# A change to a kernel

A Trainium2 kernel in raw Bass for eight cores. Each change is traced through the code before it is run; then its result is given, and at the end why.

## The inputs

From the reference program:

~~~python
kernel_name = 'mk_sandwich_d1_jaxref_1024_ee0b01'
def setup_inputs(seed: int = 0):
    np.random.seed(seed)
    _w = jnp.asarray
    def _L0_attn_setup():
        import jax, jax.numpy as jnp
        import numpy as np
        DIM = 1024
        def _circ_conv(x, key):
            D = x.shape[-1]
            return jnp.fft.irfft(jnp.fft.rfft(x, axis=-1) * jnp.fft.rfft(key), n=D, axis=-1)
        def _circ_corr(x, key):
            D = x.shape[-1]
            return jnp.fft.irfft(jnp.fft.rfft(x, axis=-1) * jnp.conj(jnp.fft.rfft(key)), n=D, axis=-1)
        key = jax.random.key(seed)
        k0, k1, k2 = jax.random.split(key, 3)
        B, T, D = (4, 2048, DIM)
        x = jax.random.normal(k0, (B, T, D), dtype=jnp.float32)
        bind_key = jax.random.normal(k1, (D,), dtype=jnp.float32) * 0.02
        unbind_key = jax.random.normal(k2, (D,), dtype=jnp.float32) * 0.02
        gate = jnp.ones((1,), dtype=jnp.float32)
        decay = jnp.asarray(0.9, dtype=jnp.float32)
        return {'x': x, 'bind_key': bind_key, 'unbind_key': unbind_key, 'gate': gate, 'decay': decay}
    _L0_attn_in = _L0_attn_setup()
    def _L0_ffn_setup():
        import jax, jax.numpy as jnp
        import numpy as np
        DIM = 1024
        HIDDEN = 3072
        SCALE = 1.0 / 127.0
        def _dequant(w_int, dtype):
            return w_int.astype(dtype) * jnp.asarray(SCALE, dtype)
        key = jax.random.key(seed)
        k_x, k_g, k_u, k_d = jax.random.split(key, 4)
        x = jax.random.normal(k_x, (4, 2048, DIM), dtype=jnp.float32)
        w_gate = jax.random.randint(k_g, (HIDDEN, DIM), -127, 128, dtype=jnp.int32)
        w_up = jax.random.randint(k_u, (HIDDEN, DIM), -127, 128, dtype=jnp.int32)
        w_down = jax.random.randint(k_d, (DIM, HIDDEN), -127, 128, dtype=jnp.int32)
        return {'x': x, 'w_gate': w_gate, 'w_up': w_up, 'w_down': w_down}
    _L0_ffn_in = _L0_ffn_setup()
    _d = {
        "L0_attn_x": _L0_attn_in["x"],
        "L0_attn_bind_key": _L0_attn_in["bind_key"],
        "L0_attn_unbind_key": _L0_attn_in["unbind_key"],
        "L0_attn_gate": _L0_attn_in["gate"],
        "L0_attn_decay": _L0_attn_in["decay"],
        "L0_ffn_w_gate": _L0_ffn_in["w_gate"],
        "L0_ffn_w_up": _L0_ffn_in["w_up"],
        "L0_ffn_w_down": _L0_ffn_in["w_down"],
    }
    _x0 = _d["L0_attn_x"]
    _d["L0_attn_x"] = jax.random.normal(jax.random.fold_in(jax.random.key(seed), 1), (8, 2048, 1024), dtype=_x0.dtype)
    del _x0
    return _d
~~~

## The kernel

This version passes the check below. Parts that the changes do not touch are left out, as marked.

~~~python
import itertools
import numpy as np
from contextlib import ExitStack
import concourse.bass as bass
import concourse.mybir as mybir
from concourse.bass_utils import run_bass_kernel_spmd
F32 = mybir.dt.float32
F16 = mybir.dt.float16
BF16 = mybir.dt.bfloat16
I32 = mybir.dt.int32
AF = mybir.ActivationFunctionType
ALU = mybir.AluOpType
TN = 16
ND = 8
NH = 24
NSLOT = 4
EPS = 1e-5
INV_D = 1.0 / 1024.0
INV127 = 1.0 / 127.0
UPS = INV127 * INV127
SLOTS = [(e, c) for c in range(2) for e in range(NSLOT)] + [(e, c) for e in range(NSLOT, 16) for c in range(2)]
UP_END = {e: max(n for n, (f, c) in enumerate(SLOTS) if f == e) for e in range(16)}
SCAN = {16 + 24 * (ch - 2) + d: (ch, d) for ch in (2, 3) for d in range(ND)}
RETR = {25 + 24 * (t // 4 - 2) + 4 * (t % 4) - (t == 15): t for t in range(8, 16)}
X1 = {s + 2: t for s, t in RETR.items()}
LN2 = {s + 3: t for s, t in RETR.items()}
STAT = {16 + 2 * i: 12 + i for i in range(4)}
# ... lines 28 to 36 stand in the diff
        self.sem, self.step, self.at, self.n, self.counting = sem, step, at, 0, counting
    def up(self, *item):
        self.n += self.step
        self.at[item] = self.n
        return self.sem, self.step
    def __getitem__(self, item):
        item = item if isinstance(item, tuple) else (item,)
        return self.sem, self.at.get(item, self.step) if self.counting else self.at[item]
def build_nc():
    at = {}
    program(at, True)
    return program(at, False)
def wslot(e):
    return e % 4 if e < 12 else e % 3
def wprev(e):
    return max((f for f in range(e) if wslot(f) == wslot(e)), default=None)
def program(at, counting):
    nc = bass.Bass("TRN2", target_bir_lowering=False)
    xin = nc.dram_tensor("xin", [TN, 128, 1024], F32, kind="ExternalInput")
    hki = nc.dram_tensor("hki", [128, 789], F32, kind="ExternalInput")
# ... lines 57 to 71 left out
    def sbuf(name, cols, dt, nbytes, off=None):
        if off is None:
            off = top[0]
            top[0] += (nbytes + 31) // 32 * 32
        return nc.alloc_sbuf_tensor_at(name, [128, cols], dt, offset=off), off
# ... lines 77 to 83 left out
    HOFF = [h0 + 2048 * e for e in range(NH)]
# ... lines 85 to 110 left out
    MA, TA, MB, TB, GF = col("ma"), col("ta"), col("mb"), col("tb"), col("gf")
    assert top[0] <= 229368, top[0]
    LF, _ = sbuf("lf", 512, F32, 2048, HOFF[0])
    CST, _ = sbuf("cst", 256, F16, 512, HOFF[1])
    CSE, _ = sbuf("cse", 384, F16, 768, HOFF[1] + 512)
    HKF, _ = sbuf("hkf", 789, F32, 3156, HOFF[2])
    WARM, _ = sbuf("warm", 512, BF16, 1024, HOFF[5])
    HK, _ = sbuf("hk", 789, BF16, 1578, HOFF[8])
    CSP, _ = sbuf("csp", 512, F16, 1024, HOFF[9])
    WGU.append(sbuf("wgu3", 2048, F16, 4096, HOFF[12])[0])
    XH = [[sbuf(f"xh{c}_{i}", 1024, F16, 2048, HOFF[b + i])[0] for i in range(4)] for c, b in enumerate((20, 12, 20, 20))]
    ZT = [sbuf(f"zt{c}", 4096, BF16, 8192, HOFF[b])[0] for c, b in enumerate((16, 8, 16, 16))]
    XT = [sbuf(f"xt{i}", 1024, F16, 2048, HOFF[14 + i])[0] for i in range(2)]
# ... lines 124 to 127 left out
    JNK = [sbuf(f"jnk{i}", 1024, BF16, 2048, HOFF[6 + i])[0] for i in range(2)]
    JNK.append(sbuf("jnk2", 1024, BF16, 2048, X2SOFF)[0])
    X2S1, _ = sbuf("x2s1", 1024, F16, 2048, HOFF[4])
    X2S2 = [sbuf(f"x2s2{i}", 1024, F16, 2048, WDOFF + 5 * 8192 + 2048 * i)[0] for i in range(2)]
    X2N, _ = sbuf("x2n", 8192, F16, 16384, XOFF[8])
    WP = [[sbuf(f"wp{i}{j}", 2048, F16, 4096, o)[0] for j, o in enumerate(oo)]
          for i, oo in enumerate(((XOFF[0], XOFF[1]), (XOFF[2], XOFF[3]), (XOFF[7], HOFF[22])))]
    WPH, _ = sbuf("wph", 8192, F16, 16384, HOFF[16])
    WS = [[sbuf(f"ws{i}{j}", 1536, F16, 3072, XOFF[4] + 6144 * i + 3072 * j)[0] for j in range(2)] for i in range(2)]
    HALL1, _ = sbuf("hall1", 22 * 1024, F16, 22 * 2048, HOFF[0])
    HTOP, _ = sbuf("htop", 2 * 1024, F16, 2 * 2048, XOFF[2])
    WA = [[sbuf(f"wa{k}{j}", 2048, F16, 4096, o)[0] for j, o in enumerate(oo)]
          for k, oo in ((8, (WDOFF + 4 * 8192, WDOFF + 4 * 8192 + 4096)), (9, (HOFF[20], WOFF[1])),
                        (10, (XOFF[7], HOFF[22])), (11, (WOFF[2], WOFF[0])))]
    TA_ = [sbuf(f"ta{i}", 2048, F16, 4096, XOFF[i])[0] for i in range(4)]
    TS = (dict(zip((5, 6, 7, 4), ((TA_[0], 512, 0), (TA_[1], 512, 0), (TA_[2], 512, 0), (TA_[3], 512, 0)))),
          dict(zip((5, 6, 7, 4), (None, (WGU[0], 512, 0), (WGU[1], 512, 0), (WGU[2], 512, 0)))))
    U2 = [sbuf(f"u2{j}", 512, F32, 2048, o)[0] for j, o in enumerate((GOFF, VOFF[0]))]
    U3 = [sbuf(f"u3{j}", 512, F32, 2048, o)[0] for j, o in enumerate((X2SOFF, VOFF[1]))]
    SILP = SIL + [sbuf(f"silp{i}", 512, F16, 1024, VOFF[1] + 2048 + 1024 * i)[0] for i in range(2)]
    TW1, _ = sbuf("tw1", 6144, F16, 12288, XOFF[12])
    X2TOFF = HOFF[0] - 16384
    TW2 = [sbuf(f"tw2{q}", 2048, F16, 4096, o)[0] for q, o in enumerate((XOFF[15], GOFF + 2048, X2TOFF))]
    TW4, _ = sbuf("tw4", 6144, F16, 12288, X2TOFF + 4096)
    SH = [[sbuf(f"sh{i}{j}", 1536, F16, 3072, o)[0] for j, o in enumerate(oo)]
          for i, oo in enumerate(((XOFF[7], XOFF[6] + 1024, WOFF[2]), (XOFF[0], XOFF[0] + 3072, XOFF[3]),
                                  (XOFF[4], XOFF[4] + 3072, XOFF[4] + 6144)))]
# ... lines 155 to 161 stand in the diff
    PT = ps("pt", 1024, F16)
    SR = [PA[:, 0:512], PA[:, 512:1024], PS[:], PC[:, 0:512], PC[:, 512:1024]]
    RP = [PB, PC]
    sca_in, cst_in, hk_in, cse_in, csp_in, idn_in = (dsig(n) for n in ("sca", "cst", "hk", "cse", "csp", "idn"))
    x_in = [dsig(f"xin{t}") for t in range(TN)]
    w_in = [dsig(f"wg{i}") for i in range(NSLOT)]
    wd_in = [dsig(f"wd{i}") for i in range(6)]
    wp_in = {(hf, s, j): dsig(f"wp{hf}{s}{j}") for hf in range(2) for s in range(3) for j in range(2)}
    spilled = [dsig(f"sp{t}") for t in range(TN)]
    x_back = [dsig(f"rl{t}") for t in range(TN)]
    stored = [dsig(f"st{t}") for t in range(TN)]
    stored_last = dsig("st11b")
    key_done, zf_done, scanned, retrieved, turned = (sig(n) for n in ("key", "zf", "scan", "retr", "turn"))
    gate_done, up_done, block_done, down_done, prod_done = (sig(n) for n in ("gate", "up", "block", "down", "prod"))
    v_const, bn_done, stat_done, zt_v, s8_done, v_half = (sig(n) for n in ("vconst", "bn", "stat", "ztv", "s8", "vhalf"))
    v_done, x1_done, x2t_v, folded, fold_strip = (sig(n) for n in ("v", "x1", "x2tv", "fold", "gfold"))
    h_done, token_sum, part_done, fin_done = (sig(n) for n in ("h", "tsum", "part", "fin"))
    down_sum, h_sum, c_done = (sig(n) for n in ("dsum", "hsum", "cdone"))
    a_const, xh_a, zt_a, sq_done, sqx_done, x2_done, x2t_a = (
# ... lines 181 to 190 left out
    PAIRS = ((8, 9, 10, 11), tuple(range(12)))
    PAIR_BANKS, pair_free, DB, db_free = [{}, {}], {}, [], {}
    ring = ["pc", "pc1", "ps", "pa0", "pa1", "pb0", "pb1"]
    last = {"pc": v_done[15, 1], "pc1": v_done[15, 1], "ps": zt_v[3, 5], "pa0": silu_done[30], "pa1": h_done[30],
            "pb0": silu_done[31], "pb1": h_done[31]}
    for hf in range(2):
        pair_free[hf, "start"] = dict(last)
        for k in PAIRS[hf]:
            a0, b0, c0, a1, c1, b1, spare = ring
            PAIR_BANKS[hf][k] = ((a0, b0, c0), (a1, b1, c1))
            pair_free[hf, k, b0], pair_free[hf, k, b1] = last[b0], last[b1]
            last.update({a0: silu_part[hf, k, 0], b0: silu_part[hf, k, 3], c0: part_done[hf, k, "c12", 0],
# ... lines 203 to 205 left out
        ring = [b1, a1, c1, spare, b0, c0, a0]
        DB.append([dict(a=spare, b=a1, c=b0), dict(a=a0, b=c0, c=b1), dict(a=c1, b=a1, c=spare), dict(a=b0, b=c0, c=a0, d=a1)])
        for j in range(4):
            for n in ("abc", "abcd")[j == 3]:
                db_free[hf, j, n] = last[DB[hf][j][n]]
            last.update({DB[hf][j]["a"]: y_done[8 * hf + j, 0], DB[hf][j]["b"]: y_done[8 * hf + 4 + j, 0],
                         DB[hf][j]["c"]: y_done[8 * hf + j, 1]})
    BK = {"pa0": PA[:, 0:512], "pa1": PA[:, 512:1024], "pb0": PB[:, 0:512], "pb1": PB[:, 512:1024],
          "pc": PC[:, 0:512], "pc1": PC[:, 512:1024], "ps": PS[:]}
    GU = ((PA, "pa0", "pa1"), (PB, "pb0", "pb1"))
    x2t3 = X2T[:].rearrange("p (d t) -> p d t", d=ND)
    pt3 = PT[:].rearrange("p (d t) -> p d t", d=ND)
    zt3 = ZT[0][:].rearrange("p (d t) -> p d t", d=ND)
    def x2_buf(t):
        return X2S2[t % 2] if t >= 8 else X2S1 if t % 2 else X2S
    def hcol(hf, f, col, n):
        ten, f = (HTOP, f - 22) if hf and f >= 22 else ((HALL, HALL1)[hf], f)
        return ten[:, 1024 * f + col:1024 * f + col + n]
    def x2n(c, d, i=None):
        if i is None:
            return X2N[:].rearrange("p (i c d t) -> p i c d t", c=2, d=ND, t=128)[:, :, c, d, :]
        o = 2048 * i + 1024 * c + 128 * d
        return X2N[:, o:o + 512].rearrange("p (d t) -> p d t", d=4)
    def tw(p, q):
        if p in (1, 2, 3, 7):
            row, c = {1: (0, 0), 2: (1, 0), 3: (1, 512), 7: (0, 512)}[p]
            return WD[:].rearrange("p (k r c) -> p k r c", r=2, c=1024)[:, 4 * q:4 * q + 4, row, c:c + 512]
# ... lines 233 to 244 stand in the diff
            if wait:
                e.wait_ge(*wait)
            for sg in range(4):
                i = e.matmul(bank[:, 128 * sg:512], XH[ch][sg][:, 128 * d:128 * d + 128], L[:, 0:512 - 128 * sg],
                             start=(sg == 0), stop=(sg == 3), skip_group_check=True)
            i.then_inc(*scanned.up(ch, d))
        def key_products(fc):
            if fc == 0:
                e.wait_ge(*v_const["hk"])
            for a in range(ND):
                i = e.matmul(PC[:, 512 * fc:512 * fc + 512], HK[:, 135 * fc + a:135 * fc + a + 128],
                             HK[:, 270 + a:270 + a + 512], start=(a == 0), stop=(a == ND - 1))
            i.then_inc(*key_done.up(fc))
        def scan_first():
            e.wait_ge(*v_const["l"])
            e.wait_ge(*xh_a[0])
            e.wait_ge(*xh_p[0])
            for d in range(ND):
                i = e.matmul(PA[:, 128 * d:128 * d + 128], XH[0][0][:, 128 * d:128 * d + 128], L[:, 0:128],
                             start=True, stop=True)
            i.then_inc(*zf_done.up())
        def scan_next(d, wait, first=False):
            if wait:
                e.wait_ge(*wait)
            if first:
                e.wait_ge(*a_const["l2"])
            for sg in range(4):
                if first and sg:
# ... lines 273 to 278 left out
        def retrieve(t, fc, wait=None):
# ... lines 280 to 283 left out
            for a in range(ND):
                if fc == 0 and t == 0 and a in (0, 4):
                    e.wait_ge(*(zt_v["first"] if a == 0 else zt_a["first"]))
# ... lines 287 to 305 left out
        def turn(t, *waits):
# ... lines 307 to 311 left out
            i.then_inc(*turned.up(t))
        def gate_up(n, half):
# ... lines 314 to 317 left out
            if n == 0 and half == 0:
                e.wait_ge(*x2t_a[0])
                e.wait_ge(*x2t_v[3])
            if n == 4 and half == 0:
                e.wait_ge(*x2t_v[6])
                e.wait_ge(*x2t_a[7])
# ... lines 324 to 341 left out
        scan_next(0, zt_v["first"], first=True)
        scan_next(2, None)
        scan_next(1, zt_a["first"])
# ... lines 345 to 368 left out
        turn(1, x2t_a[0])
# ... lines 370 to 389 left out
        for s in range(16, 64):
# ... lines 391 to 401 left out
            if s in RETR:
                retrieve_folded(RETR[s])
            if s in TURN:
                turn(TURN[s], x2t_a[TURN[s] - 1])
        def block(hf, k, m, p, key, first, last):
# ... lines 407 to 415 left out
            for d in range(4):
                w = S[:, col + 128 * d:col + 128 * d + 128] if raw is None else wcol(hf, k, raw[0], 1024 * m + raw[1] + 128 * d, 128)
                i = e.matmul(BK[key], w, moving(d), start=(first and d == 0), stop=(last and d == 3), skip_group_check=True)
# ... lines 419 to 459 left out
        def product(hf, j, p, key, first, last, lo=0, hi=512, ks=range(NH // 2)):
            for k in ks:
# ... lines 462 to 470 left out
                i = e.matmul(BK[key][:, 0:256] if lo else BK[key][:, 0:hi], w, tw(p, k // 4)[:, k % 4, lo:hi],
                             start=(first and k == 0), stop=(last and k == NH // 2 - 1), skip_group_check=True)
            if ks[-1] == NH // 2 - 1:
                i.then_inc(*prod_done.up(hf, j, p, lo))
        def p1(hf, j, ks=range(12)):
# ... lines 476 to 479 left out
        def p2(hf, j, ks=range(12)):
# ... lines 481 to 515 left out
        def down(hf):
            half = range(6), range(6, 12)
            p1(hf, 0); p1(hf, 1); p2(hf, 0); p5(hf, 0); p6(hf, 0); p2(hf, 1, half[0]); p7(hf, 0); p2(hf, 1, half[1]); p4(hf, 0); p3(hf, 0)
            p5(hf, 1); p6(hf, 1); p1(hf, 2); p7(hf, 1); p2(hf, 2); p4(hf, 1); p3(hf, 1)
            p5(hf, 2); p6(hf, 2); p1(hf, 3, half[0]); p7(hf, 2); p1(hf, 3, half[1]); p4(hf, 2); p3(hf, 2)
            p5(hf, 3); p6(hf, 3); p2(hf, 3, half[0]); p7(hf, 3); p2(hf, 3, half[1]); p4(hf, 3); p3(hf, 3)
        free.update(pc=v_done[15, 1], pc1=v_done[15, 1], ps=zt_v[3, 5],
                    pa0=silu_done[30], pa1=h_done[30], pb0=silu_done[31], pb1=h_done[31])
        for k in PAIRS[0]:
            pair(0, k)
            if k in (8, 9):
                turn(6 + k, x2t_a[5 + k])
        down(0)
# ... lines 529 to 531 left out
        down(1)
    def vector_program(e):
# ... lines 534 to 561 left out
        def x2t_out(t):
            e.wait_ge(*turned[t])
            e.tensor_copy(x2t3[:, :, 128 * t:128 * t + 128], pt3).then_inc(*x2t_v.up(t))
# ... lines 565 to 595 left out
        def token_sums(hf, i, last=False):
            def blk(r, c):
                return x2n(c, 4 * r, i) if hf else x2t3[:, 4 * r:4 * r + 4, 512 * c + 128 * i:512 * c + 128 * i + 128]
            def tv(p):
                if hf == 1 and p == 5:
                    return blk(0, 1)
                return TS[hf][p][0][:].rearrange("p (d t) -> p d t", d=4)[:, :, 128 * i:128 * i + 128]
            if last:
                e.tensor_tensor(tv(4), blk(1, 0), tv(6), ALU.subtract).then_inc(*token_sum.up(hf, i, 4))
                return
            e.tensor_tensor(tv(7), blk(1, 1), blk(0, 1), ALU.subtract).then_inc(*token_sum.up(hf, i, 1))
            e.wait_ge(*token_sum[hf, i, 1])
            e.tensor_tensor(tv(5), blk(0, 1), blk(0, 0), ALU.subtract).then_inc(*token_sum.up(hf, i, 2))
            e.wait_ge(*token_sum[hf, i, 2])
            e.tensor_tensor(tv(6), blk(1, 1), tv(5), ALU.subtract).then_inc(*token_sum.up(hf, i, 3))
            e.wait_ge(*token_sum[hf, i, 3])
            if hf == 0:
                e.tensor_tensor(tv(4), blk(1, 0), tv(6), ALU.subtract).then_inc(*token_sum.up(hf, i, 4))
# ... lines 614 to 622 left out
        e.tensor_copy(zt3[:, 0:4, 0:128], PA[:].rearrange("p (d t) -> p d t", d=ND)[:, 0:4, :]).then_inc(*zt_v.up("first"))
# ... lines 624 to 660 left out
        x2t_out(1)
# ... lines 662 to 665 left out
        x2t_out(2)
        x1_add(4)
        x2t_out(3)
# ... lines 669 to 674 left out
        x2t_out(4)
        h_out(0)
        x2t_out(5)
        x2t_out(6)
# ... lines 679 to 689 left out
        for s in range(16, 64):
# ... lines 691 to 702 left out
            if s in RETR:
                v_folded(RETR[s])
            if s in STAT:
                stats(STAT[s])
            if s in FOLD:
                fold(FOLD[s])
            if s in TSUM:
                if s == 41:
                    for t in range(4):
                        e.wait_ge(*spilled[t][0])
                token_sums(0, TSUM[s])
        def part(hf, k, name, m, dst, bank, src):
            e.tensor_tensor(dst, BK[bank], src[:], ALU.add).then_inc(*part_done.up(hf, k, name, m))
        def h_part(hf, k, i, r, c, src):
            e.wait_ge(*silu_part[hf, k, i])
            e.scalar_tensor_tensor(hcol(hf, 2 * k + r, 512 * c, 512), SILP[i][:], UPS, src,
                                   ALU.mult, ALU.mult).then_inc(*part_done.up(hf, k, "h", i))
        def pair(hf, k):
            (a0, b0, c0), (a1, b1, c1) = PAIR_BANKS[hf][k]
            e.wait_ge(*block_done[hf, k, 1, 2])
# ... lines 723 to 731 stand in the diff
            part(hf, k, "c22", 0, U3[0][:], c0, U3[0])
            e.wait_ge(*pair_copy[hf, k, "u3", 1])
            part(hf, k, "c22", 1, U3[1][:], c1, U3[1])
            e.wait_ge(*part_done[hf, k, "c22", 1])
            h_part(hf, k, 1, 1, 1, U3[1][:])
            e.wait_ge(*block_done[hf, k, 0, 3])
            part(hf, k, "c12", 0, U2[0][:], c0, U2[0])
            e.wait_ge(*block_done[hf, k, 1, 4])
            h_part(hf, k, 3, 1, 0, BK[b1])
            e.wait_ge(*block_done[hf, k, 1, 3])
            part(hf, k, "c12", 1, BK[c1], c1, U2[1])
            e.wait_ge(*part_done[hf, k, "c12", 1])
            h_part(hf, k, 2, 0, 1, BK[c1])
        def add_back(t, cols=((0, 1024),)):
            for i, (lo, hi) in enumerate(cols):
                e.wait_ge(*y_done[t, i if len(cols) > 1 else 1])
                if i == 0:
# ... lines 749 to 755 stand in the diff
        def down_weight_sums(p, q):
            if p == 5:
                for i in (2 * q, 2 * q + 1):
                    e.wait_ge(*wd_in[i][0])
                if q == 0:
                    for t in range(12, 16):
                        e.wait_ge(*x2_done[t])
                        e.wait_ge(*spilled[t][0])
                e.tensor_tensor(tw(5, q), tw(7, q), tw(1, q), ALU.subtract).then_inc(*down_sum.up(5, q))
            elif p == 6:
                e.wait_ge(*down_sum[5, q])
                if q == 1:
                    e.wait_ge(*turned[15])
                if q == 2:
                    e.wait_ge(*block_done[0, 11, 1, 3])
                e.tensor_tensor(tw(6, q), tw(3, q), tw(5, q), ALU.subtract).then_inc(*down_sum.up(6, q))
            elif p == 7:
                e.wait_ge(*down_sum[5, q])
                e.tensor_tensor(tw(7, q), tw(3, q), tw(7, q), ALU.subtract).then_inc(*down_sum.up(7, q))
# ... lines 775 to 778 left out
        def h_sums(hf, j, part, which):
            if part == 0:
                if hf:
                    src = HALL1[:].rearrange("p (k r c) -> p k r c", r=2, c=1024)
                else:
                    src = HALL[:].rearrange("p (k r c) -> p k r c", r=2, c=1024)[:, 0:11, :, :]
                a11, a12, a21, a22 = (src[:, :, r, c + 128 * j:c + 128 * j + 128] for c in (0, 512) for r in range(2))
                sums = [SH[hf * (1 + j % 2)][i][:, 0:1408].rearrange("p (k c) -> p k c", c=128) for i in range(3)]
                e.wait_ge(*part_done[hf, 10, "h", 2])
            else:
                a11, a12, a21, a22 = (hcol(hf, 22 + r, c + 128 * j, 128) for c in (0, 512) for r in range(2))
                sums = [SH[hf * (1 + j % 2)][i][:, 1408:1536] for i in range(3)]
                e.wait_ge(*part_done[hf, 11, "h", 2])
            for i in which:
                if i == 1:
                    if hf == 0:
                        e.wait_ge(*(prod_done[0, j - 1, 5, 0] if j else block_done[0, 10, 1, 3]))
                    else:
                        e.wait_ge(*(prod_done[1, j - 2, 3, 0] if j > 1 else block_done[1, 10 + j, 1, 3]))
                    e.tensor_tensor(sums[0], a21, a22, ALU.add).then_inc(*h_sum.up(hf, j, part, 1))
                elif i == 2:
                    e.wait_ge(*h_sum[hf, j, part, 1])
                    if hf == 0:
                        e.wait_ge(*(prod_done[0, j - 1, 6, 0] if j else block_done[0, 11, 1, 3]))
                    e.tensor_tensor(sums[1], sums[0], a11, ALU.subtract).then_inc(*h_sum.up(hf, j, part, 2))
                elif i == 3:
                    e.wait_ge(*h_sum[hf, j, part, 1])
                    e.tensor_tensor(a21, a11, a21, ALU.subtract).then_inc(*h_sum.up(hf, j, part, 3))
                else:
                    e.wait_ge(*h_sum[hf, j, part, 2])
                    if hf == 0:
                        e.wait_ge(*(prod_done[0, j - 1, 3, 0] if j else block_done[0, 11, 1, 3]))
                    e.tensor_tensor(sums[2], a12, sums[1], ALU.subtract).then_inc(*h_sum.up(hf, j, part, 4))
        def row_stats(hf, j, t, i, n, src):
            s = STA[:, 12 * j + (48 if t % 8 >= 4 else 0):][:, 0:6 * n]
            e.bn_stats(s[:, 6 * i:6 * i + 6], src).then_inc(*bn_done.up("y", t, i))
            if i == n - 1:
                e.wait_ge(*bn_done["y", t, i])
                e.bn_aggr(MV[:, 2 * t:2 * t + 2], s).then_inc(*stat_done.up("y", t))
        def tile_pair(hf, j):
# ... lines 819 to 827 stand in the diff
                row_stats(hf, 0, ta, 1, 4, a[:, 256:512])
            else:
                row_stats(hf, j, ta, 0, 2, a)
            e.wait_ge(*down_copy[hf, j, "u3"])
            e.tensor_tensor(U3[0][:], c, U3[0][:], ALU.add).then_inc(*c_done.up(hf, j, "c22"))
            e.wait_ge(*c_done[hf, j, "c22"])
            if last:
                d = BK[DB[hf][j]["d"]][:, 0:256]
                e.tensor_tensor(c[:, 0:256], c[:, 0:256], U2[0][:, 0:256], ALU.add).then_inc(*c_done.up(hf, j, "c", 0))
                e.wait_ge(*db_free[hf, j, "d"])
# ... lines 838 to 853 stand in the diff
                e.wait_ge(*prod_done[hf, j, 3, 256])
                row_stats(hf, 0, ta, 3, 4, d)
            else:
# ... lines 857 to 864 stand in the diff
            add_back(ta, ((0, 512), (512, 768), (768, 1024)) if last else ((0, 1024),))
        for k in PAIRS[0]:
            if k == 10:
                down_weight_sums(5, 0); down_weight_sums(6, 0)
            if k == 11:
                down_weight_sums(5, 1); down_weight_sums(6, 1)
                h_sums(0, 0, 0, (1, 3))
            pair(0, k)
        h_sums(0, 0, 1, (1,))
        h_sums(0, 0, 0, (2,))
        h_sums(0, 0, 1, (2, 3))
        down_weight_sums(5, 2); down_weight_sums(6, 2)
        for q in range(3):
            down_weight_sums(7, q)
        for q in range(3):
# ... lines 880 to 892 stand in the diff
            pair(1, k)
        h_sums(1, 0, 1, (1, 2, 3, 4))
        for j in range(4):
            tile_pair(1, j)
    def scalar_program(e):
        def xhat(t, lo=0, hi=1024):
            e.wait_ge(*rows["nb1", t])
            dst = XH[t // 4][t % 4] if t < 8 else XT[t % 2]
            e.activation(dst[:, lo:hi], X[t][:, lo:hi], AF.Identity, bias=NB1[:, t:t + 1],
                         scale=R1[:, t:t + 1]).then_inc(*xh_a.up(t))
        def gate_strip(fc):
            e.wait_ge(*key_done[fc])
            e.activation(G[:, 512 * fc:512 * fc + 512], PC[:, 512 * fc:512 * fc + 512], AF.Identity, bias=0.0,
                         scale=SCA[:, 1:2]).then_inc(*a_const.up("g", fc))
        def next_out(d):
            e.wait_ge(*scanned[0, d])
            e.activation(ZT[0][:, 512 * d + 128:512 * d + 512], SR[d % 5][:, 0:384], AF.Identity, bias=0.0,
                         scale=1.0).then_inc(*zt_a.up(0, d))
        def square(t):
# ... lines 912 to 918 left out
        def square_x(t):
            e.wait_ge(*x1_done[t])
            j = next(turns) if t < 8 else 2
            if junk_last[j]:
                e.wait_ge(*junk_last[j])
            e.activation(JNK[j][:], X[t][:], AF.Square, bias=MV[:, 2 * t:2 * t + 1], scale=-1.0,
                         accum_out=SQX[:, t:t + 1]).then_inc(*sqx_done.up(t))
            junk_last[j] = sqx_done[t]
        turns = itertools.cycle((0, 1))
        junk_last = [None, None, None]
        def x2_scale(t, *waits):
            e.wait_ge(*rows["nb3", t])
            for w in waits:
                e.wait_ge(*w)
            e.activation(x2_buf(t)[:], X[t][:], AF.Identity, bias=NB3[:, t:t + 1],
                         scale=R3[:, t:t + 1]).then_inc(*x2_done.up(t))
        def x2t_out(t):
            e.wait_ge(*turned[t])
            if t < 8:
                dst = x2t3[:, :, 128 * t:128 * t + 128]
            else:
                o = 2048 * (t % 4) + 1024 * (t // 4 - 2)
                dst = X2N[:, o:o + 1024].rearrange("p (d t) -> p d t", d=ND)
                e.wait_ge(*spilled[8 + t % 4][0])
            e.activation(dst, pt3, AF.Identity, bias=0.0, scale=1.0).then_inc(*x2t_a.up(t))
# ... lines 944 to 963 left out
        e.activation(zt3[:, 4:8, 0:128], PA[:].rearrange("p (d t) -> p d t", d=ND)[:, 4:8, :], AF.Identity, bias=0.0,
                     scale=1.0).then_inc(*zt_a.up("first"))
# ... lines 966 to 982 left out
        square_x(0)
        square(2)
        x2_scale(0)
        square_x(1)
        x2t_out(0)
        square(3)
        x2_scale(1)
        square_x(2)
        square_x(3)
        x2_scale(2, turned[0])
        square(5)
        x2_scale(3, turned[1])
        square(4)
        square_x(5)
        e.wait_ge(*v_const["z"])
        e.activation(ONCE[:], NHF[:], AF.Silu, bias=Z[:], scale=1.0)
        square_x(4)
        x2_scale(5, turned[3])
        square(6)
        x2_scale(4, turned[2])
        square(7)
        silu(0)
        square_x(6)
        square_x(7)
        x2_scale(6, turned[4])
        silu(1)
        x2_scale(7, turned[5])
        silu(2)
        x2t_out(7)
# ... lines 1012 to 1023 left out
        for s in range(16, 64):
            if s % 2 == 0:
                silu(s // 2)
            if s in LN2 and s < 63:
                square_x(LN2[s])
            if s in X2:
                if X2[s] == 8:
                    e.wait_ge(*fold_strip["diff"])
                x2_scale(X2[s], *([turned[X2[s] - 2]] if X2[s] >= 10 else []))
            if s in X2T2:
                x2t_out(X2T2[s])
            if s in RETR:
                if s == 25:
                    e.wait_ge(*turned[6])
                square(RETR[s])
        def pair(hf, k):
            (a0, b0, c0), (a1, b1, c1) = PAIR_BANKS[hf][k]
            first = k == PAIRS[hf][0]
            def copy(name, m, dst, bank):
                e.activation(dst, BK[bank], AF.Identity, bias=0.0, scale=1.0).then_inc(*pair_copy.up(hf, k, name, m))
            def seed(m, a, b):
                e.wait_ge(*block_done[hf, k, m, 1])
                e.wait_ge(*pair_free[hf, k, b])
                copy("p1", m, BK[b], a)
            def silu_of(i, src):
                if not first:
                    e.wait_ge(*part_done[hf, k - 1, "h", i])
                elif hf == 0 and i < 2:
                    e.wait_ge(*h_done[30 + i])
                elif hf == 1:
# ... lines 1054 to 1065 stand in the diff
                    e.wait_ge(*(part_done[hf, k - 1, "c12", 1] if m else silu_part[hf, k - 1, 2]))
                elif m == 1:
                    e.wait_ge(*(fin_done[7, 0] if hf else x1_done[14]))
                else:
                    e.wait_ge(*(c_done[0, 3, "c", 0] if hf else zt_v[3, 5]))
                copy("u2", m, U2[m][:], b)
            e.wait_ge(*block_done[hf, k, 0, 2])
            silu_of(0, BK[a0])
            for m, b in ((0, b0), (1, b1)):
                e.wait_ge(*block_done[hf, k, m, 7])
                if not first:
                    e.wait_ge(*(part_done[hf, k - 1, "h", 1] if m else silu_part[hf, k - 1, 1]))
                elif m == 1:
                    e.wait_ge(*(fin_done[3, 0] if hf else x1_done[15]))
# ... lines 1080 to 1089 stand in the diff
            e.activation(dst, src, AF.Identity, bias=0.0, scale=1.0).then_inc(*down_copy.up(hf, j, name))
        def seed_down(hf, j):
            e.wait_ge(*prod_done[hf, j, 1, 0])
            e.wait_ge(*db_free[hf, j, "b"])
            copy("p1", hf, j, BK[DB[hf][j]["b"]], BK[DB[hf][j]["a"]])
        def keep_u2(hf, j):
            e.wait_ge(*prod_done[hf, j, 6, 0])
            e.wait_ge(*(c_done[hf, j - 1, "c", 0] if j else silu_part[hf, 11, 2]))
            copy("u2", hf, j, U2[0][:], BK[DB[hf][j]["b"]])
        def keep_u3(hf, j):
            e.wait_ge(*prod_done[hf, j, 7, 0])
            e.wait_ge(*(y_done[8 * hf + 3 + j, 1] if j else silu_part[hf, 11, 1]))
            copy("u3", hf, j, U3[0][:], BK[DB[hf][j]["b"]])
        def scale_row(hf, j, t):
            a, b, c = (BK[DB[hf][j][n]] for n in "abc")
            e.wait_ge(*rows["r1y", t])
            e.wait_ge(*(fin_done[t - 1, 0] if j else part_done[hf, 11, "h", 2]))
            pieces = [(0, 512, b), (512, 1024, U3[0][:])] if t % 8 >= 4 else [(0, 512, a), (512, 1024, c)]
            if t == 11:
                pieces[1:] = [(512, 768, c[:, 0:256]), (768, 1024, BK[DB[hf][j]["d"]][:, 0:256])]
            for i, (lo, hi, src) in enumerate(pieces):
                e.activation(V[t % 8 < 4][:, lo:hi], src, AF.Identity, bias=0.0, scale=R1[:, t:t + 1]).then_inc(*y_done.up(t, i))
        def down(hf):
            ta, tb = 8 * hf, 8 * hf + 4
            seed_down(hf, 0); seed_down(hf, 1)
# ... lines 1115 to 1130 stand in the diff
        down(1)
        e.wait_ge(*fin_done[11, 2])
        e.dma_start(out=out[11, :, 768:1024], in_=xr(11, 768, 1024)).then_inc(*stored_last.up(0))
    def gpsimd_program(e):
        def row(name, t, dst, src, s1, s2, op0, op1):
            e.tensor_scalar(dst[:, t:t + 1], src, s1, s2, op0, op1).then_inc(*rows.up(name, t))
        def power(name, t, dst):
            e.wait_ge(*rows[name + "a", t])
            e.tensor_tensor(dst[:, t:t + 1], dst[:, t:t + 1], NHF[:], ALU.pow).then_inc(*rows.up(name, t))
        def ln1_rows(t):
            e.wait_ge(*stat_done[t])
            row("r1a", t, R1, MV[:, 2 * t + 1:2 * t + 2], EPS, 1.0, ALU.add, ALU.mult)
            power("r1", t, R1)
            e.wait_ge(*rows["r1", t])
            row("nb1", t, NB1, MV[:, 2 * t:2 * t + 1], R1[:, t:t + 1], -1.0, ALU.mult, ALU.mult)
        def xhat(t, lo=0, hi=1024):
            e.wait_ge(*rows["nb1", t])
            dst = XH[t // 4][t % 4] if t < 8 else XT[t % 2]
            e.tensor_scalar(dst[:, lo:hi], X[t][:, lo:hi], R1[:, t:t + 1], NB1[:, t:t + 1], ALU.mult,
# ... lines 1150 to 1154 left out
        def lna_first(t):
# ... lines 1156 to 1159 left out
            row("ta", t, TA, MA[:, t:t + 1], MA[:, t:t + 1], EPS, ALU.mult, ALU.subtract)
        def lna_last(t):
            e.wait_ge(*sq_done[t])
            e.wait_ge(*rows["ta", t])
            row("r2a", t, R2, SQV[:, t:t + 1], INV_D, TA[:, t:t + 1], ALU.mult, ALU.subtract)
            power("r2", t, R2)
        def ln2_first(t):
# ... lines 1167 to 1169 left out
            row("tb", t, TB, MB[:, t:t + 1], MB[:, t:t + 1], EPS, ALU.mult, ALU.subtract)
        def ln2_last(t):
            e.wait_ge(*sqx_done[t])
            e.wait_ge(*rows["tb", t])
# ... lines 1174 to 1187 left out
        def load_pair(hf, k, j, *waits):
            for w in waits:
                e.wait_ge(*w)
            if hf and k >= 3 and j == 0:
                e.wait_ge(*block_done[1, k - 3, 1, 3])
            if (hf, k) == (1, 2):
                dst = WPH[:].rearrange("p (b c) -> p b c", c=1024)[:, 4 * j:4 * j + 4, 0:512]
                src = wgu[2 * k + j, :, :].rearrange("p (b c) -> p b c", c=512)
            else:
                dst, src = (WP[k % 3] if hf else WA[k - 8])[j][:], wgu[2 * k + j, :, :]
            e.dma_start(out=dst, in_=src).then_inc(*wp_in[hf, k % 3, j].up(hf, k))
# ... lines 1199 to 1269 left out
        for s in range(16, 64):
# ... lines 1271 to 1281 left out
            if s in RETR:
                t = RETR[s]
# ... lines 1284 to 1290 left out
            if s == 29:
                load_pair(0, 8, 0, fold_strip["gm"])
                load_pair(0, 8, 1)
# ... lines 1294 to 1297 left out
            if s == 53:
                load_pair(0, 9, 0, scanned[3, 7])
            if s == 55:
                load_pair(0, 9, 1, up_done[UP_END[13]])
            if s == 61:
                load_pair(0, 10, 0, spilled[7][0])
                load_pair(0, 10, 1)
            if s == 63:
                load_pair(0, 11, 0, up_done[UP_END[14]])
                load_pair(0, 11, 1, up_done[UP_END[15]])
# ... lines 1308 to 1310 left out
        weight_sums(0, 10, 1)
        load_wd(4)
        weight_sums(0, 11, 0)
        weight_sums(0, 11, 1)
        e.wait_ge(*turned[15])
        load_wd(5)
        def down(t):
            e.wait_ge(*stat_done["y", t])
            row("r1ya", t, R1, MV[:, 2 * t + 1:2 * t + 2], EPS, 1.0, ALU.add, ALU.mult)
            power("r1y", t, R1)
            e.wait_ge(*rows["r1y", t])
            row("gf", t, GF, MV[:, 2 * t:2 * t + 1], R1[:, t:t + 1], NC2[:, t:t + 1], ALU.mult, ALU.add)
        down(4); down(0); down(5)
        load_pair(1, 0, 0, stored[4][0], stored[0][0])
        load_pair(1, 0, 1)
        down(1); down(6)
        load_pair(1, 1, 0, stored[5][0], stored[1][0])
        load_pair(1, 1, 1)
        down(2)
# ... lines 1330 to 1338 stand in the diff
            if k + 3 < NH // 2:
                load_pair(1, k + 3, 0, *([prod_done[0, 3, 4, 0]] if k == 2 else []))
                load_pair(1, k + 3, 1)
            if k + 2 < NH // 2:
                weight_sums(1, k + 2, 0)
                weight_sums(1, k + 2, 1)
        for t in ORD_OUT[1]:
            down(t)
    def sync_program(e):
        for t in range(TN):
            if t >= 5:
                e.wait_ge(*x_in[t - 5][0])
            elif t == 2:
                e.wait_ge(*x_in[0][0])
            e.dma_start(out=X[t][:], in_=xin[t, :, :]).then_inc(*x_in[t].up(0))
            if t == 0:
                e.dma_start(out=HKF[:], in_=hki[:, :]).then_inc(*hk_in.up(0))
            if t == 1:
                e.dma_start(out=CSE[:], in_=csei[:, :]).then_inc(*cse_in.up(0))
            if t == 3:
                e.dma_start(out=CSP[:], in_=cspi[:, :]).then_inc(*csp_in.up(0))
                e.dma_start(out=IDN[:], in_=idni[:, :]).then_inc(*idn_in.up(0))
        for t in range(TN):
            e.wait_ge(*x1_done[t])
# ... lines 1363 to 1366 left out
        def store(t):
            for j, (lo, hi) in enumerate(((0, 512), (512, 768)) if t == 11 else ((0, 1024),)):
                e.wait_ge(*fin_done[t, j])
                dst = out[t, :, lo:hi] if t == 11 else dram3(t, out)
                e.dma_start(out=dst, in_=xr(t, lo, hi)).then_inc(*stored[t].up(j))
# ... lines 1372 to 1376 left out
        e.wait_ge(*prod_done[0, 1, 4, 0])
# ... lines 1378 to 1386 left out
        for t in range(TN):
            e.wait_ge(*stored[t][1 if t == 11 else 0])
# ... lines 1389 to 1442 left out
~~~

## The check

Each version is built for the chip and then run in the instruction-level simulator with its race detector on. The run must end, and the outputs must be finite and agree with the reference within bounds. A version can fail by a data race, a semaphore race, a deadlock, NaN or inf, wrong values, a read of memory that it has not written, or a refusal by the build. The simulator fills memory that was never written with NaN and refuses most reads of bytes that still belong to an earlier tile. The race detector takes semaphore waits and drains, with what follows from them, as order. Queue order serves between TensorE's matmuls and transposes, except in the row-tile case below; on another engine it does not order a compute instruction's write after an earlier compute instruction's read, whatever the distance. It also counts as data races, when nothing orders them, two engines on one PSUM bank and 32-partition quadrant, reads included; two matmuls from different row tiles of one tiling mode into one bank and quadrant; and two Pool instructions in which different Q7 cores both read or both write the same 16 partitions, the cores being counted from each operand's start partition. A wait on an engine's compute instruction covers its earlier compute instructions. Most reads of SBUF or PSUM bytes last written under another tensor's name are refused, padding included.

## Change 1, to the kernel above

~~~diff
--- before.py
+++ after.py
@@ -28,9 +28,9 @@
 XHAT = {24 + 4 * i: 12 + i for i in range(4)}
 FOLD = {26 + 4 * i: 12 + i for i in range(4)}
 TSUM = {41 + 2 * i: i for i in range(4)}
-X2 = {s + 4: t for s, t in RETR.items() if s + 4 < 64}
-TURN = {s + 7: t for s, t in RETR.items() if s + 7 < 64}
-X2T2 = {s + 8: t for s, t in RETR.items() if s + 8 < 64}
+X2 = {s + 4: t for s, t in RETR.items() if t < 14}
+TURN = {s + 7: t for s, t in RETR.items() if t < 14}
+X2T2 = {s + 8: t for s, t in RETR.items() if t < 13}
 ORD_OUT = [tuple(t for j in range(4) for t in (8 * hf + 4 + j, 8 * hf + j)) for hf in range(2)]
 class Sig:
     def __init__(self, sem, step, at, counting):
@@ -155,7 +155,8 @@
     XR = [None] * TN
     for t, o in zip(ORD_OUT[0][0:4] + ORD_OUT[1], XOFF[0:4] + XOFF[8:12] + WOFF + [XOFF[7]]):
         XR[t] = sbuf(f"xr{t}", 1024, F32, 4096, o)[0]
-    HR = [sbuf(f"hr{i}", 4096, F32, 16384, HOFF[8 * i])[0] for i in range(2)]
+    HR = [sbuf(f"hr{i}", 4096, F32, 16384, HOFF[8 * i])[0] for i in range(3)]
+    HRP = {6: (0, 0), 2: (1, 256), 7: (1, 0), 3: (2, 256)}
     ps = lambda n, cols, dt: es.enter_context(nc.psum_tensor(n, [128, cols], dt))
     PA, PB, PC = ps("pa", 1024, F32), ps("pb", 1024, F32), ps("pc", 1024, F32)
     PS = ps("psc", 512, F32)
@@ -233,12 +234,12 @@
         ten, o = (TW1, 2048 * q) if p == 5 else (TW2[q], 0) if p == 6 else (TW4, 2048 * q)
         return ten[:, o:o + 2048].rearrange("p (k c) -> p k c", c=512)
     def xr(t, lo=0, hi=1024):
-        if t in (6, 2, 7, 3):
-            o = 256 * (t in (6, 2))
-            return HR[t < 4][:].rearrange("p (b c) -> p b c", c=512)[:, :, o:o + 128]
+        if t in HRP:
+            i, o = HRP[t]
+            return HR[i][:].rearrange("p (b c) -> p b c", c=512)[:, :, o:o + 128]
         return XR[t][:, lo:hi]
     def dram3(t, ap):
-        return ap[t, :, :].rearrange("p (b c) -> p b c", c=128) if t in (6, 2, 7, 3) else ap[t, :, :]
+        return ap[t, :, :].rearrange("p (b c) -> p b c", c=128) if t in HRP else ap[t, :, :]
     def tensor_program(e):
         free = {}
         def scan_group(ch, d, bank, wait):
@@ -723,9 +724,10 @@
             if hf == 1 and k == 0:
                 e.wait_ge(*prod_done[0, 3, 4, 0])
                 e.wait_ge(*stored[6][0])
-                e.wait_ge(*stored[7][0])
             if hf == 1 and k == 4:
                 e.wait_ge(*stored[2][0])
+                e.wait_ge(*stored[7][0])
+            if hf == 1 and k == 8:
                 e.wait_ge(*stored[3][0])
             h_part(hf, k, 0, 0, 0, BK[a1])
             e.wait_ge(*pair_copy[hf, k, "u3", 0])
@@ -749,7 +751,7 @@
                     e.wait_ge(*rows["gf", t])
                     e.wait_ge(*x_back[t][0])
                 v = V[t % 8 < 4][:, lo:hi]
-                if t in (6, 2, 7, 3):
+                if t in HRP:
                     v = v.rearrange("p (b c) -> p b c", c=128)
                 e.scalar_tensor_tensor(xr(t, lo, hi), v, GF[:, t:t + 1], xr(t, lo, hi),
                                        ALU.subtract, ALU.add).then_inc(*fin_done.up(t, i))
@@ -819,9 +821,6 @@
             a, b, c = (BK[DB[hf][j][n]] for n in "abc")
             ta, tb = 8 * hf + j, 8 * hf + 4 + j
             last = (hf, j) == (1, 3)
-            if hf and not last and j < 3:
-                h_sums(1, j + 1, 0, (1, 2, 3, 4))
-                h_sums(1, j + 1, 1, (1, 2, 3, 4))
             e.wait_ge(*prod_done[hf, j, 2, 0])
             if last:
                 row_stats(hf, 0, ta, 0, 4, a[:, 0:256])
@@ -838,16 +837,16 @@
                 e.tensor_tensor(d, c[:, 256:512], U2[0][:, 256:512], ALU.add).then_inc(*c_done.up(hf, j, "c", 1))
             else:
                 e.tensor_tensor(c, c, U2[0][:], ALU.add).then_inc(*c_done.up(hf, j, "c", 0))
-            more = hf == 0 and j < 3
+            more = j < 3
             if more:
-                h_sums(0, j + 1, 0, (1,))
-                h_sums(0, j + 1, 1, (1,))
+                h_sums(hf, j + 1, 0, (1,))
+                h_sums(hf, j + 1, 1, (1,))
             row_stats(hf, j, tb, 0, 2, U3[0][:])
             e.wait_ge(*prod_done[hf, j, 4, 0])
             row_stats(hf, j, tb, 1, 2, b)
             if more:
-                h_sums(0, j + 1, 0, (2, 3))
-                h_sums(0, j + 1, 1, (2, 3))
+                h_sums(hf, j + 1, 0, (2, 3))
+                h_sums(hf, j + 1, 1, (2, 3))
             e.wait_ge(*prod_done[hf, j, 3, 0])
             if last:
                 row_stats(hf, 0, ta, 2, 4, c[:, 0:256])
@@ -857,8 +856,11 @@
                 row_stats(hf, j, ta, 1, 2, c)
             add_back(tb)
             if more:
-                h_sums(0, j + 1, 0, (4,))
-                h_sums(0, j + 1, 1, (4,))
+                h_sums(hf, j + 1, 0, (4,))
+                h_sums(hf, j + 1, 1, (4,))
+            if hf == 0 and j < 2:
+                for i in (2 * j, 2 * j + 1):
+                    token_sums(1, i)
             if (hf, j) == (0, 3):
                 for i in range(4):
                     token_sums(1, i, last=True)
@@ -880,13 +882,9 @@
             down_weight_sums(4, q)
         h_sums(0, 0, 0, (4,))
         h_sums(0, 0, 1, (4,))
+        e.wait_ge(*x2t_a[15])
         for j in range(4):
             tile_pair(0, j)
-            if j in (0, 1):
-                for i in (2 * j, 2 * j + 1):
-                    if i == 0:
-                        e.wait_ge(*x2t_a[15])
-                    token_sums(1, i)
         for k in PAIRS[1]:
             if k == 11:
                 h_sums(1, 0, 0, (1, 2, 3, 4))
@@ -1054,12 +1052,13 @@
                     e.wait_ge(*(part_done[0, 11, "h", i] if i < 2 else fin_done[3, 0]))
                 e.activation(SILP[i][:], src, AF.Silu, bias=Z[:], scale=INV127).then_inc(*silu_part.up(hf, k, i))
             seed(0, a0, b0)
-            if first:
-                if hf:
-                    scale_row(0, 3, 3)
-                else:
-                    square_x(15)
+            if first and hf:
+                scale_row(0, 3, 7)
+            elif first:
+                square_x(15)
             seed(1, a1, b1)
+            if first and hf:
+                scale_row(0, 3, 3)
             for m, b in ((0, b0), (1, b1)):
                 e.wait_ge(*block_done[hf, k, m, 6])
                 if not first:
@@ -1080,10 +1079,14 @@
                 else:
                     e.wait_ge(*(y_done[7, 1] if hf else sqx_done[15]))
                 copy("u3", m, U3[m][:], b)
+            if hf == 0 and k < 11:
+                x2t_out(5 + k)
             e.wait_ge(*part_done[hf, k, "c22", 0])
             silu_of(1, U3[0][:])
             e.wait_ge(*block_done[hf, k, 0, 4])
             silu_of(3, BK[b0])
+            if hf == 0 and k < 10:
+                x2_scale(6 + k, turned[4 + k])
             e.wait_ge(*part_done[hf, k, "c12", 0])
             silu_of(2, U2[0][:])
         def copy(name, hf, j, dst, src):
@@ -1115,16 +1118,11 @@
             keep_u2(hf, 0); keep_u3(hf, 0); scale_row(hf, 0, tb)
             keep_u2(hf, 1); scale_row(hf, 0, ta); seed_down(hf, 2); keep_u3(hf, 1); scale_row(hf, 1, tb + 1)
             keep_u2(hf, 2); scale_row(hf, 1, ta + 1); keep_u3(hf, 2); seed_down(hf, 3); scale_row(hf, 2, tb + 2)
-            keep_u2(hf, 3); scale_row(hf, 2, ta + 2); keep_u3(hf, 3); scale_row(hf, 3, tb + 3)
+            keep_u2(hf, 3); scale_row(hf, 2, ta + 2); keep_u3(hf, 3)
             if hf:
-                scale_row(hf, 3, ta + 3)
+                scale_row(hf, 3, tb + 3); scale_row(hf, 3, ta + 3)
         for k in PAIRS[0]:
             pair(0, k)
-            if k == 8:
-                x2t_out(14)
-                x2_scale(15, turned[13])
-            if k == 9:
-                x2t_out(15)
         down(0)
         for k in PAIRS[1]:
             pair(1, k)
@@ -1330,9 +1328,9 @@
         weight_sums(1, 0, 0)
         weight_sums(1, 0, 1)
         down(7)
+        down(3)
         load_pair(1, 2, 0, prod_done[0, 3, 4, 0])
         load_pair(1, 2, 1)
-        down(3)
         weight_sums(1, 1, 0, prod_done[0, 3, 6, 0], h_sum[0, 3, 1, 4])
         weight_sums(1, 1, 1)
         for k in range(NH // 2):
~~~

### Trace

1. Hunks in order.
 - X2, TURN and X2T2 are filtered by t instead of by s.
 - HR gains a third tile at HOFF[16]. HRP maps 6→(0,0), 2→(1,256), 7→(1,0), 3→(2,256), and `xr`, `dram3` and `add_back` follow it.
 - Vector `pair`: `stored[7]` moves from k=0 to k=4 and `stored[3]` from k=4 to k=8.
 - `tile_pair`: half 1's `h_sums` move to the interleaved places, and `token_sums(1,i)` move in before `add_back(ta)`. The wait on `x2t_a[15]` moves ahead of the loop.
 - Scalar `pair`: `scale_row(0,3,7)` moves in after `seed(0)` and `scale_row(0,3,3)` after `seed(1)`. x2t_out(13..15) and x2_scale(14,15) move in too.
 - Pool: `down(3)` goes ahead of `load_pair(1,2,…)`.

2. Tables. RETR gives t=8..15 at s=25, 29, 33, 37, 49, 53, 57, 60. X2 loses t=14 (s=61). TURN is unchanged (t=13 at 60). X2T2 loses t=13 (s=61). The new scalar pair gives k=8: x2t_out(13), x2_scale(14, turned[12]); k=9: x2t_out(14), x2_scale(15, turned[13]); k=10: x2t_out(15). Each tile still appears once.

3. Can the transposes deadlock? Tensor runs `turn(14, x2t_a[13])` after pair 8 and `turn(15, x2t_a[14])` after pair 9. x2t_out(13) needs turned[13], from s=60. x2_scale(14) sits inside scalar pair 8, behind waits on that pair's own blocks and parts, so turn(14) can follow. x2t_out(14) in pair 9 and x2t_out(15) in pair 10 follow likewise. PT is rewritten only after the x2t_a waits, and X2S2[t%2] only after turned[12] or turned[13]. No cycle.

4. X[14] is now read later. TW1 covers XOFF[12..14] and TW2[0] covers XOFF[15]. `down_weight_sums(5,0)` waits `x2_done[t]` for 12..15 before its first write. x2_done[15] comes from scalar pair 9, and the vector engine waits for it at k=10, after its own pair 9. `down_weight_sums(6,1)` waits turned[15] at k=11, and tensor issues that turn after pair 9. Ordered and reachable.

5. `token_sums(1,i)`: these write WGU[1], X2N in place and WGU[0], and read X2N. `e.wait_ge(*x2t_a[15])` before the loop covers X2N, and that increment comes in scalar pair 10. Weights of pair 11 that share WOFF[0] were consumed before the prod_done waits earlier in `tile_pair`. Only vector order changes, and each sum waits on its predecessor.

6. Half 1's `h_sums`: for j+1=1, 2, 3 they write SH[2], SH[1], SH[2]. For j+1=2 the gate is `prod_done[1,0,3,0]`, for j+1=3 `prod_done[1,1,3,0]`; for j+1=1 it is `block_done[1,11,1,3]`. Parts 1, then 2 and 3, then 4 take the order half 0 has, against the same `down(hf)` sequence, so p5, p6, p7 and p3 get their sums in sequence. The remaining `h_sum` waits are inside the function and move with it.

7. `scale_row` inside pair(1,0): after half 0 the ring gives b1' = old c0 = DB[3]["b"], whose last use is y_done[7,0]. seed(1) waits for that, and scale_row(0,3,7) stands before it. Old b0 = DB[3]["a"] becomes c1', freed by y_done[3,0], emitted after seed(1) and before the copies of blocks 6 and 7. scale_row(0,3,7) now follows block_done[1,0,0,1]; block 1's own waits are left out, so nothing is concluded about a cycle there.

8. HR against H rows. One H row is 2048 bytes. HR[i] covers eight rows, and a tile takes 512 bytes in each: o=0 bytes 0..511 (columns 0..255), o=256 bytes 1024..1535 (columns 512..767). Tile 6 lies in rows 0–7, tiles 2 and 7 in rows 8–15, tile 3 in rows 16–23. Vector pair(1,k) writes rows 2k and 2k+1: k=0 waits stored[6], k=4 waits stored[2] and stored[7], k=8 waits stored[3]. For vector writes every tile is covered.

9. Who else writes rows 16–23 in half 1? WPH is at HOFF[16], filled by load_pair(1,2,j) at `[:, 4*j:4*j+4, 0:512]` of 1024 fp16 columns: bytes 0..1023 per row. Tile 3 has 1024..1535. Disjoint, so this load is safe against it.

10. The other writer is `WP[2] = (XOFF[7], HOFF[22])`. WP[2][1] is 4096 contiguous bytes from HOFF[22], which is rows 22 and 23 whole. It is filled by load_pair(1,5,1), since 5%3=2 and k≠2. Before the change HR covered rows 0–15 only. Now bytes 1024..1535 of rows 22 and 23 belong to tile 3 (b=6 and 7 of HR[2]), and sync's DMA for `out[3]` reads them.

11. What orders load_pair(1,5,1) after that store? The Pool loop at k=2 calls `load_pair(1, k + 3, 0, prod_done[0,3,4,0])` and then `load_pair(1, k + 3, 1)`. Inside, j=0 waits block_done[1,2,1,3]; j=1 adds nothing. Tensor reaches that block after scalar's pair(1,0), whose silu_of(2) or (3) waits `fin_done[3, 0]`. That proves the vector result exists, not that its store has been read out. The explicit Pool waits on `stored` name tiles 4, 0, 5 and 1.

12. Could another engine carry stored[3] there? Vector takes it only at pair(1,8), six pairs after block_done[1,2,1,3]. Its earlier waits are on stored[6] (k=0) and, at k=4, stored[2] and stored[7]. Each tile has its own `stored` signal, and sync's final waits on all tiles come at the end. The Trainium skill's DMA page says two DMAs have no order between them without waiting on the first's completion semaphore, and queue position does not replace it. Parts of `weight_sums` and of sync are left out; no printed line supplies the edge.

13. Consequence: the store's read of HR[2] and the load's write of WP[2][1] overlap in 2×512 bytes per partition with nothing between. In time the store probably finishes first, so values would likely stay right, but a detector that goes by waits still reports it.

14. Pool order: down(3) now precedes load_pair(1,2,0). down(3) waits stat_done["y",3], produced in tile_pair(0,3) from half 0 products, with no dependence on that load.

15. Forecast. The X2 rescheduling, token sums and half 1 sums close on printed waits. The one open place is tile 3's move to rows 16–23, where WP[2][1] is loaded for pair 5 without waiting for stored[3]. The missing order does not depend on timing, so a data race is the expected first failure; a hidden wait or a cycle around block 1 of pair(1,0) is the smaller uncertainty.

Verdict before the run: it fails with a data race (chance of passing: 9 in 100).

### Result

The version failed with a data race.

~~~text
RaceCondition: Single-core race (core 0)
WRITE(wp21_147) without proper synchronization with prior op READ(hr2_201) that updates s_st3 to 16, but this WRITE only waited on s_st3 >= 0. Both are SDMA packets (numbered per (queue, engine) ring, over the whole run, in the order their producers registered them): prior is packets on HWDGE queue of SP (qSPDynamicHW) engines 0,1,2,3,4,5,6,7,8,9,10,11,12,13,14,15 (#51 on engine 0); current is packets on SWDGE queue 0 (qPoolDynamic) engines 0,1,2,3,4,5,6,7,8,9,10,11,12,13,14,15 (#41 on engine 0): different DMA queues, and nothing but a waited semaphore orders packets across queues. Remedy: wai [cut]
Prior Instruction I-302 :  SP DMACopy out=[dt.float32@out_set+393216:[[128, 1024], [1, 1], [1, 128]]] in=[dt.float32@hr2_201_set+256:[[4096, 128], [512, 8], [1, 128]]] queue=qSPDynamicHW mode=Copy oob_is_err=True cce_op=AluOpType.bypass single_packet=False ant_dge_precooked=False  update:S[s_st3]+=16
Current Instruction I-1076 :  PL DMACopy out=[dt.float16@wp21_147_set:[[2048, 128], [1, 2048]]] in=[dt.int32@wgu_set+2883584:[[2048, 128], [1, 2048]]] queue=qPoolDynamic mode=Copy oob_is_err=True cce_op=AluOpType.bypass single_packet=False ant_dge_precooked=False  update:S[s_wp121]+=16
~~~

## Trying a fix

Steps 10 to 12 found this: I-302 stores tile 3 from `hr2` (`s_st3`); I-1076 loads `wp21`, source 2883584 = 11 · 262144, hence k=5, j=1. The Pool must wait for `stored[3][0]` before `load_pair(1, 5, 1)`, the first WP[2][1] load; later ones then follow.

~~~diff
--- before.py
+++ after.py
@@ -1337,5 +1337,5 @@
             if k + 3 < NH // 2:
                 load_pair(1, k + 3, 0, *([prod_done[0, 3, 4, 0]] if k == 2 else []))
-                load_pair(1, k + 3, 1)
+                load_pair(1, k + 3, 1, *([stored[3][0]] if k == 2 else []))
             if k + 2 < NH // 2:
                 weight_sums(1, k + 2, 0)
~~~

The full count of `stored[3]` shows that the store has finished reading rows 22 and 23, so the overlapping load is ordered. `down(3)` stands earlier on the Pool and the store needs only `fin_done[3, 0]`, so no cycle is visible in printed lines. No space or count changes. The remaining risk is a second fault hidden behind this one, in the moved half 1 `h_sums` or in left-out reload lines. Chance of passing: 82 in 100.

The patched version passed the check.

The run confirms that the one wait closes the race and that no further fault was hidden behind it; the patched version was not run on a chip. It cures the fault and keeps the whole change. Any overlap of tile 3's store with this load and the Pool work behind it is given up. "The store needs only `fin_done[3, 0]`" is false: sync runs in program order and passes its `x1_done` waits before any store. The calls of `store` are left out, so the waits in front of tile 3's store are not all printed, and only the passing run shows that the new wait closes no cycle. The forecast's left-out reload lines remain unread.

## Why change 1 failed

The deciding rule, in the Trainium skill's DMA page, is that DMAs on different queues, here SP's store and the Pool's load, are ordered only by a waited completion semaphore; `fin_done[3, 0]` shows that the result exists, not that its store has read it. Before the change tile 3 lay in HR[1], rows 8 to 15, which no WP buffer touches, and vector's wait at k == 4 guarded it. A chip has the same missing order; a corrupted `out[3]` is possible there (not run).

The trace in hindsight. The forecast was right, and by the right cause: steps 10 to 12 decided it. Step 12 states its rule too broadly: within one ring, that is one queue of one DMA engine, a later packet's write does come after an earlier packet's read. The store and the load are on different queues, so the conclusion holds. One detail of step 8 is false, without effect on the verdict: in half 1 `hcol` sends f = 22 and 23 to `HTOP` at XOFF[2], so vector's pair(1,11) does not write rows 22 and 23 at HOFF; the waits still cover the rows that vector does write. Step 7 left a possible cycle around block 1 of pair(1,0) open because lines are left out; the patched version keeps that order and passes, so no deadlock lies there. Step 12 rested partly on left-out lines of `weight_sums` and sync; the message's `s_st3 >= 0` confirms that none supplied the edge. Step 13's guess that the store finishes first was not tested.

To carry over. When a change moves a buffer that a store reads onto bytes shared by address with other names, list every later writer of those bytes, DMA loads on other queues included, and find for each what orders it after the store's read. Across queues or engines a wait on the store's completion semaphore does this, made by the issuing engine itself or passed on to it through another engine's wait.
